# A change to a kernel

A Trainium2 kernel in raw Bass for eight cores. Each change is traced through the code before it is run; then its result is given, and at the end why.

## The inputs

From the reference program:

~~~python
kernel_name = 'mk_seq_postln_d1_jaxref_r4_db0c2b'
~~~

The reference program's inputs, by name, type and shape, before any split over the cores:

~~~text
L0_attn_hidden_states: float32 [2, 2048, 512]
L0_attn_Wq: float32 [512, 512]
L0_attn_bq: float32 [512]
L0_attn_Wk: float32 [256, 512]
L0_attn_bk: float32 [256]
L0_attn_Wv: float32 [256, 512]
L0_attn_bv: float32 [256]
L0_attn_Wo: float32 [512, 512]
L0_attn_bo: float32 [512]
L0_attn_rand_matrix: float32 [16, 32]
L0_ffn_gate_W_packed: int32 [4096, 256]
L0_ffn_gate_scales: float32 [4096, 16]
L0_ffn_up_W_packed: int32 [4096, 256]
L0_ffn_up_scales: float32 [4096, 16]
L0_ffn_down_W_packed: int32 [512, 2048]
L0_ffn_down_scales: float32 [512, 128]
~~~

## The kernel

This version passes the check below. Parts that the changes do not touch are left out, as marked.

~~~python
from contextlib import ExitStack
import concourse.bass as bass
from concourse import mybir
ALU = mybir.AluOpType
ACT = mybir.ActivationFunctionType
AX = mybir.AxisListType
F32 = mybir.dt.float32
F16 = mybir.dt.float16
I32 = mybir.dt.int32
U16 = mybir.dt.uint16
P = 128
CORES = 8
HID = 512
# ... lines 14 to 16 left out
D = HID // HEADS
E = D // 2
BATCH = 2
SEQ = 2048
TOKENS = BATCH * SEQ
MLP = 4096
TB = TOKENS // CORES
QUARTERS = SEQ // TB
TT = TB // P
KT = HID // P
KVW = KV_HEADS * D
QKV = HID + 2 * KVW
HALF_HEADS = HEADS // 2
HALF_ROWS = TB // 2
QK_JOBS = (KVW + HID) // P
JOBS_OF = (range(0, 4), range(4, 6))
NORM_HEADS = KV_HEADS + HEADS
# ... lines 34 to 38 left out
UC = 512
UNIT_KINDS = (("hidden", 0), ("hidden", 1), ("hidden", 2), ("down", 0), ("hidden", 3), ("down", 1))
UPC = len(UNIT_KINDS)
ALL_UNITS = CHUNKS * UPC
UW = 2 * UC
# ... lines 44 to 52 stand in the diff
G_SCALE = X1_SCALE * FFN_SCALE
FP4_BITS = 2.0 ** 14
LN_EPS = 1e-5
NORM_EPS = 1e-6
TWO_PI = 6.283185307179586
HALF_TURN = 3.1415925
ROUND = 1.5 * 2.0 ** 23
GELU_C = 0.7978845608028654
GELU_A = 0.044715
# ... lines 62 to 65 left out
C_SIGN = C_ONES4 + 4
C_BIAS = C_SIGN + 1
C_END = C_BIAS + QK_JOBS
BOTH = ((0, HALF_ROWS), (HALF_ROWS, TB))
STEPS = ([(0, lo, hi) for lo, hi in BOTH] + [(c, 0, TB) for c in range(1, CHUNKS - 1)] +
         [(CHUNKS - 1, lo, hi) for lo, hi in BOTH])
TURNS = [(c, nt, lo, hi) for c, lo, hi in STEPS for nt in range(NT)]
# ... lines 73 to 76 left out
    return max(t for t, (c, _, lo, hi) in enumerate(TURNS) if c == chunk and (row is None or lo <= row < hi))
# ... lines 78 to 81 left out
class Own:
    def __init__(self, eng, sem):
        self.eng, self.sem, self.n = eng, sem, 0
# ... lines 85 to 87 left out
    def wait(self, but=0):
        self.eng.wait_ge(self.sem, self.n - but)
    def done(self, ins):
        self.tick(ins)
        self.wait()
def build(nc, xblk, x_rows, wqkv_d, wo_d, r_d, consts_d, bv_d, bo_d, table_d, codes_d, scales_d, out):
    with ExitStack() as ctx:
        def sb(name, cols, dt=F32):
            return ctx.enter_context(nc.sbuf_tensor(name, [P, cols], dt))
        def sem(name):
            return ctx.enter_context(nc.semaphore(name))
        def carve(t, off, cols, dt=F32):
            size = 2 if t.dtype == F16 else 4
            nbytes = cols * (2 if dt in (F16, U16) else 4)
            v = t[:, off // size:(off + nbytes) // size]
            return v if t.dtype == dt else v.bitcast(dt)
        WCOLS = QKV // 2
        PART = KT * WCOLS
        ZA = sb("zone_a", HALF_HEADS * KV_HEADS * TT * D)
        ZB = sb("zone_b", QK_JOBS * 3 * TB)
        ZC = sb("zone_c", 2 * 2 * PART, F16)
# ... lines 109 to 128 stand in the diff
        MISC = sb("misc", sum(n for _, n in misc_cols))
        part_of, at = {}, 0
        for name, n in misc_cols:
            part_of[name] = MISC[:, at:at + n]
            at += n
        cst, bv, bo, stat = (part_of[n] for n in ("cst", "bv", "bo", "stat"))
        biases, scratch, turns = (part_of[n] for n in ("biases", "scratch", "turns"))
        rdir = part_of["rdir"]
        norms = part_of["norms"].rearrange("p (t n) -> p t n", t=TT)
        score = part_of["score"].rearrange("p (u n) -> p u n", u=UNITS)
# ... lines 139 to 148 stand in the diff
        weights = [W0[:, :], carve(ZA, 0, WBUF, F16), carve(ZB, 0, WBUF, F16)]
        wqkv = ZC[:, :].rearrange("p (c h k n) -> p c h k n", c=2, h=2, k=KT)
        zbuf = carve(ZC, 0, 2 * TB).rearrange("p (b n) -> p b n", b=2)
        gelu = carve(ZC, 8 * TB, 2 * TB).rearrange("p (b n) -> p b n", b=2)
        inter32 = carve(ZC, 16 * TB, 2 * TB).rearrange("p (b n) -> p b n", b=2)
# ... lines 154 to 168 stand in the diff
            base = ((u % UPC) * 2 + half) * UW
            return weights[(u // UPC) % 3][:, base:base + UW]
        def hidden_weight(c, m, kt, half, nt):
            base = (kt % 2) * UC + (kt // 2 * 2 + m) * P
# ... lines 173 to 175 left out
        def two(t, n, cols):
            return t[:, (n % 2) * cols:(n % 2 + 1) * cols]
        def by_nibble(v):
            return v.rearrange("p (n c) -> p n c", n=2)
        bank = [ctx.enter_context(nc.psum_tensor(f"bank{b}", [P, 512], F32))[:, :] for b in range(8)]
        job, value_bank, norm_bank = bank[0:4] + bank[2:4], bank[4:6], bank[6]
        feat = (bank[0:2], bank[7:8])
        row_bank = bank[4:8]
        gate, up, down = bank[0:2], bank[2:4], bank[4:8]
        x_loaded = [sem(f"x_loaded_{k}") for k in range(KT)]
# ... lines 186 to 202 stand in the diff
        feat_ready, feat_used = sem("feat_ready"), sem("feat_used")
        ang_ready = sem("ang_ready")
        dif_ready, dif_ready_pool, dif_used = sem("dif_ready"), sem("dif_ready_pool"), sem("dif_used")
        sin_ready, sin2_ready = sem("sin_ready"), sem("sin2_ready")
# ... lines 207 to 213 stand in the diff
        weight_hi, weight_lo = sem("weight_hi"), sem("weight_lo")
        gate_ready, up_ready = sem("gate_ready"), sem("up_ready")
        gate_squared, z_ready, tanh_ready = sem("gate_squared"), sem("z_ready"), sem("tanh_ready")
        inter_ready, inter_hi, inter_lo = sem("inter_ready"), sem("inter_hi"), sem("inter_lo")
        down_ready = sem("down_ready")
        out_ready, out_written = sem("out_ready"), sem("out_written")
        own_sem, own_dq_sem = sem("vector_own"), sem("vector_own_dequant")
        block = ctx.enter_context(nc.Block())
# ... lines 222 to 231 stand in the diff
            eng.wait_ge(score_ready, half * TT + tt + 1)
            eng.wait_ge(value_used, tt // 2 + 1)
            shape = [P, HALF_HEADS // 2, KV_HEADS, D]
            lo = quarter * (HALF_HEADS // 2)
            hi = lo + HALF_HEADS // 2
            own_nc.tensor_tensor(
                prod[half][:, lo:hi, :, tt, :],
                score[:, half * TT + tt, :].rearrange("p (h g) -> p h g", g=KV_HEADS)[:, lo:hi, :].unsqueeze(3)
                .to_broadcast(shape),
                val[:, tt, :].rearrange("p (g d) -> p g d", d=D).unsqueeze(1).to_broadcast(shape),
                ALU.mult).then_inc(done, 1)
        def difference(eng, own_nc, u, done):
            half, tt = divmod(u, TT)
            eng.wait_ge(ang_ready, tt // 2 + 1 if half == 0 else 3)
            ge(eng, dif_used, u - 3)
            first = KV_HEADS * E if half == 0 else 0
            shape = [P, HALF_HEADS, KV_HEADS, E]
            own_nc.tensor_tensor(
                dif[:, u % 4, :].rearrange("p (h g e) -> p h g e", h=HALF_HEADS, g=KV_HEADS),
                ang[half][:, tt, first:first + HALF_HEADS * E].rearrange("p (h e) -> p h e", e=E).unsqueeze(2)
# ... lines 252 to 259 stand in the diff
            order = [n for step, n in (POOL_ORDER if pool else VECTOR_ORDER) if step == "product"]
            return max(i + 1 for i, n in enumerate(order) if n < below)
        @block.sync
        def _(sp):
            def load_weights(c, k):
                sp.dma_start(wraw[:, c, k, :], wqkv_d[c, k]).then_inc(wraw_loaded[c][k], 16)
            for k in range(KT):
                sp.dma_start(xs[:, k, :], xblk[:, k * TB:(k + 1) * TB]).then_inc(x_loaded[k], 16)
                load_weights(0, k)
            sp.dma_start(cst, consts_d).then_inc(constants_loaded, 16)
            sp.dma_start(rdir, r_d).then_inc(constants_loaded, 16)
            sp.dma_start(TAB[:, :], table_d).then_inc(table_loaded, 16)
            for k in range(KT):
                load_weights(1, k)
            sp.dma_start(bv, bv_d.partition_broadcast(P)).then_inc(biases_loaded, 16)
            sp.dma_start(bo, bo_d.partition_broadcast(P)).then_inc(biases_loaded, 16)
            def load_unit(u):
                ge(sp, c16_ready, u - 1)
                sp.dma_start(two(CODES, u, UC), codes_d[u]).then_inc(codes_loaded[u % 2], 16)
                ge(sp, w32_ready, u - 1)
# ... lines 280 to 290 stand in the diff
                sp.dma_start(out[rt * P:(rt + 1) * P, :], rows[:, rt, :]).then_inc(out_written, 16)
            sp.wait_ge(out_written, 16 * TT)
        @block.gpsimd
        def _(pool):
# ... lines 295 to 305 stand in the diff
                                        ALU.subtract).then_inc(weight_lo, 1)
            def inter_low(t):
                _, nt, lo, hi = TURNS[t]
                pool.wait_ge(inter_hi, t + 1)
                nc.gpsimd.tensor_tensor(inter[:, nt, 1, lo:hi], inter32[:, t % 2, lo:hi], inter[:, nt, 0, lo:hi],
# ... lines 311 to 318 stand in the diff
            for t in range(LAST):
                for step, n in POOL_EARLY.get(t, ()):
                    steps[step](n)
                for u in units_of_turn(t)[:1]:
                    weight_low(u)
                inter_low(t)
                for u in units_of_turn(t)[1:]:
                    weight_low(u)
        @block.scalar
        def _(act):
            def weights_high(c, k):
                act.wait_ge(wraw_loaded[c][k], 16)
                nc.scalar.activation(wqkv[:, c, 0, k, :], wraw[:, c, k, :], ACT.Copy, scale=W_SCALE).then_inc(wqkv_hi, 1)
# ... lines 332 to 340 stand in the diff
                nc.scalar.activation(norms[:, :, heads],
                                     norm_bank[:, 0:TT * NORM_HEADS].rearrange("p (t n) -> p t n", t=TT)[:, :, heads],
                                     ACT.Sqrt).then_inc(norm_ready, 1)
            def sine(u):
                if u in POOL_DIFFERENCES:
                    act.wait_ge(dif_ready_pool, differences_by(True, u + 1))
                else:
                    act.wait_ge(dif_ready, differences_by(False, u + 1))
                nc.scalar.activation(dif[:, u % 4, :], dif[:, u % 4, :], ACT.Sin, scale=HALF_TURN).then_inc(sin_ready, 1)
                act.wait_ge(sin_ready, u + 1)
                nc.scalar.activation(dif[:, u % 4, :], dif[:, u % 4, :], ACT.Square).then_inc(sin2_ready, 1)
            def rescore(u):
# ... lines 353 to 368 stand in the diff
                                     ACT.Copy, scale=X1_SCALE).then_inc(x1_hi, 1)
            def narrow(u):
                act.wait_ge(codes_loaded[u % 2], 16 * (u // 2 + 1))
                ge(act, w32_ready, u - 1)
                nc.scalar.activation(two(C16, u, UC),
                                     two(CODES, u, UC).bitcast(U16).rearrange("p (n two) -> p n two", two=2)[:, :, 0],
                                     ACT.Copy).then_inc(c16_ready, 1)
            def weight_high(u):
# ... lines 377 to 385 left out
                nc.scalar.activation(unit_weights(u, 0), two(W32, u, UW), ACT.Copy).then_inc(weight_hi, 1)
            def gate_square(t):
                _, _, lo, hi = TURNS[t]
                act.wait_ge(gate_ready, t + 1)
                ge(act, inter_ready, t - 1)
                nc.scalar.activation(zbuf[:, t % 2, lo:hi], gate[t % 2][:, lo:hi], ACT.Square,
                                     scale=GELU_A ** 0.5 / G_SCALE).then_inc(gate_squared, 1)
            def tanh(t):
                _, _, lo, hi = TURNS[t]
                act.wait_ge(z_ready, t + 1)
                nc.scalar.activation(zbuf[:, t % 2, lo:hi], zbuf[:, t % 2, lo:hi], ACT.Tanh,
                                     scale=GELU_C / G_SCALE).then_inc(tanh_ready, 1)
            def inter_high(t):
                _, nt, lo, hi = TURNS[t]
                act.wait_ge(inter_ready, t + 1)
                ge(act, down_ready, downs_before(t - NT + 1))
                nc.scalar.activation(inter[:, nt, 0, lo:hi], inter32[:, t % 2, lo:hi], ACT.Copy).then_inc(inter_hi, 1)
            for k in range(KT):
# ... lines 404 to 412 stand in the diff
                for step, n in SCALAR_EARLY.get(t, ()):
                    steps[step](n)
                for u in units_of_turn(t):
                    narrow(u)
                gate_square(t)
                for u in units_of_turn(t - 1):
                    weight_high(u)
                tanh(t)
                for step, n in SCALAR_BETWEEN.get(t, ()):
                    steps[step](n)
                inter_high(t)
        @block.vector
        def _(dve):
            own = Own(dve, own_sem)
            own_dq = Own(dve, own_dq_sem)
            def weights_low(c, k):
                dve.wait_ge(wqkv_hi, c * KT + k + 1)
                nc.vector.scalar_tensor_tensor(wqkv[:, c, 1, k, :], wraw[:, c, k, :], W_SCALE, wqkv[:, c, 0, k, :],
                                               ALU.mult, ALU.subtract).then_inc(wqkv_lo, 1)
# ... lines 432 to 450 stand in the diff
                dve.wait_ge(squared, k + 1)
                for c in range(2):
                    last = nc.vector.scalar_tensor_tensor(ring32[k][:, c * TB:(c + 1) * TB], job[k], biases[:, k:k + 1],
                                                          tab[:, c, :], ALU.add, ALU.mult)
                last.then_inc(rotated, 1)
            def value(pair):
                dve.wait_ge(value_ready, pair + 1)
                nc.vector.scalar_tensor_tensor(
                    val[:, 2 * pair:2 * pair + 2, :], value_bank[pair].rearrange("p (t n) -> p t n", t=2), 1.0 / W_SCALE,
                    bv.unsqueeze(1).to_broadcast([P, 2, KVW]), ALU.mult, ALU.add).then_inc(value_used, 1)
# ... lines 461 to 467 stand in the diff
                bank_ = feat[half][n % 2]
                count = tiles.stop - tiles.start
# ... lines 470 to 473 left out
                own.done(nc.vector.tensor_tensor(
                    mine.rearrange("p (t h e) -> p t h e", t=count, e=E),
                    bank_.rearrange("p (t h e) -> p t h e", t=count, e=E),
                    norms[:, tiles, heads].unsqueeze(3).to_broadcast([P, count, heads.stop - heads.start, E]), ALU.mult))
                own.done(nc.vector.tensor_scalar(turns, mine, ROUND, None, ALU.add))
                nc.vector.scalar_tensor_tensor(mine, turns, ROUND, mine, ALU.subtract, ALU.subtract).then_inc(ang_ready, 1)
                dve.wait_ge(ang_ready, n + 1)
            def scores(u):
# ... lines 482 to 492 stand in the diff
                of_pair = lambda base: stat[:, base + pair.start:base + pair.stop]
                y, t, v4 = of_pair(36), of_pair(40), of_pair(32)
                own.done(nc.vector.tensor_scalar(v4, var, LN_EPS, 4.0, ALU.add, ALU.mult))
                own.tick(nc.vector.tensor_scalar(t.bitcast(I32), v4.bitcast(I32), 1, None, ALU.logical_shift_right))
                own.tick(nc.vector.tensor_scalar(of_pair(44), var, LN_EPS, 16.0, ALU.add, ALU.mult))
                own.wait(but=1)
                own.tick(nc.vector.tensor_scalar(y.bitcast(I32), t.bitcast(I32), -1.0, RSQRT_SEED, ALU.mult, ALU.add))
                own.tick(nc.vector.tensor_scalar(of_pair(48), var, LN_EPS, 64.0, ALU.add, ALU.mult))
                own.wait()
                for v in (48, 44, 32):
                    for rt in pair:
                        y, t = stat[:, 36 + rt:37 + rt], stat[:, 40 + rt:41 + rt]
                        if v != 48:
                            own.wait(but=1)
                        own.tick(nc.vector.tensor_scalar(t, y, y, stat[:, v + rt:v + rt + 1], ALU.mult, ALU.mult))
                    for rt in pair:
                        y, t = stat[:, 36 + rt:37 + rt], stat[:, 40 + rt:41 + rt]
                        own.wait(but=1)
                        own.tick(nc.vector.scalar_tensor_tensor(y, t, -3.0, y, ALU.add, ALU.mult))
            def moments(rt, psum, scale):
                own.done(nc.vector.scalar_tensor_tensor(rows[:, rt, :], psum, scale, rows[:, rt, :], ALU.mult, ALU.add))
                own.done(nc.vector.bn_stats(stat[:, 6 * rt:6 * rt + 6], rows[:, rt, :]))
                nc.vector.memset(scratch, 0.0)
                own.done(nc.vector.bn_aggr(stat[:, 24 + 2 * rt:26 + 2 * rt], stat[:, 6 * rt:6 * rt + 6]))
            def standardise(rt):
# ... lines 518 to 527 stand in the diff
                    own.wait(but=1 - rt % 2)
                    standardise(rt).then_inc(x1_ready, 1)
            def second_moments(half):
                pair = (2 * half, 2 * half + 1)
                for rt in pair:
                    t = last_turn(CHUNKS - 1, rt * P)
                    dve.wait_ge(down_ready, downs_before(t) + rt - TURNS[t][2] // P + 1)
                    own.tick(nc.vector.scalar_tensor_tensor(rows[:, rt, :], down[rt], 1.0 / (INTER_SCALE * FFN_SCALE),
                                                            rows[:, rt, :], ALU.mult, ALU.add))
                for rt in pair:
                    own.wait(but=1)
                    own.tick(nc.vector.bn_stats(stat[:, 6 * rt:6 * rt + 6], rows[:, rt, :]))
                for rt in pair:
                    own.wait(but=1)
                    own.tick(nc.vector.bn_aggr(stat[:, 24 + 2 * rt:26 + 2 * rt], stat[:, 6 * rt:6 * rt + 6]))
                own.wait()
            def second_norm(half):
                inverse_root(half)
                for rt in (2 * half, 2 * half + 1):
                    own.wait(but=1 - rt % 2)
                    standardise(rt).then_inc(out_ready, 1)
            def keep_low(rt):
                dve.wait_ge(x1_hi, rt + 1)
                nc.vector.scalar_tensor_tensor(
                    xt[:, 1, :, rt * P:(rt + 1) * P], row_bank[rt].rearrange("p (k n) -> p k n", k=KT), X1_SCALE,
                    xt[:, 0, :, rt * P:(rt + 1) * P], ALU.mult, ALU.subtract).then_inc(x1_lo, 1)
            def decode(u):
                dve.wait_ge(c16_ready, u + 1)
                ge(dve, w32_ready, u - 1)
                bits = two(BITS, u, UW)
                for nib in range(2):
                    shift = 9 - 4 * nib
                    cols = slice(nib * UC, (nib + 1) * UC)
                    own_dq.tick(nc.vector.tensor_scalar(bits[:, cols], two(C16, u, UC), shift, 0x0E00,
                                                        ALU.logical_shift_left, ALU.bitwise_and))
                    own_dq.tick(nc.vector.tensor_scalar(SIGN[:, cols], two(C16, u, UC), shift + 3, 0x8000,
# ... lines 564 to 566 left out
            def rescale(u):
                own_dq.wait()
                dve.wait_ge(scales_loaded[u % 2], 16 * (u // 2 + 1))
                ge(dve, weight_lo, u - 1)
                nc.vector.scalar_tensor_tensor(
                    by_nibble(two(W32, u, UW)), by_nibble(two(BITS, u, UW).bitcast(F16)), FP4_BITS * FFN_SCALE,
                    two(SCL, u, UC).unsqueeze(1).to_broadcast([P, 2, UC]), ALU.mult, ALU.mult).then_inc(w32_ready, 1)
            def dequantise(u):
                decode(u)
                rescale(u)
# ... lines 577 to 586 stand in the diff
            for t in range(LAST):
                for step, n in VECTOR_EARLY.get(t, ()):
                    steps[step](n)
                _, _, lo, hi = TURNS[t]
# ... lines 591 to 593 left out
                nc.vector.scalar_tensor_tensor(zbuf[:, b, lo:hi], zbuf[:, b, lo:hi], 1.0, gate[b][:, lo:hi],
                                               ALU.add, ALU.mult).then_inc(z_ready, 1)
# ... lines 596 to 598 left out
                own.done(nc.vector.scalar_tensor_tensor(gelu[:, b, lo:hi], zbuf[:, b, lo:hi], 1.0, gate[b][:, lo:hi],
                                                        ALU.add, ALU.mult))
                dve.wait_ge(up_ready, t + 1)
                ge(dve, inter_lo, t - 1)
                nc.vector.scalar_tensor_tensor(inter32[:, b, lo:hi], up[b][:, lo:hi], 0.5 * INTER_SCALE / G_SCALE ** 2,
                                               gelu[:, b, lo:hi], ALU.mult, ALU.mult).then_inc(inter_ready, 1)
# ... lines 605 to 611 left out
        def _(pe):
# ... lines 613 to 620 left out
            def project_heads(part):
                if part == 1:
                    pe.wait_ge(rotated, len(JOBS_OF[0]))
                for kt in range(KT):
                    pe.wait_ge(x_lo, kt + 1)
                    pe.wait_ge(wqkv_lo, part * KT + kt + 1)
                    for k in JOBS_OF[part]:
                        col = (k - JOBS_OF[part].start) * P
                        for a, b in HALVES:
                            last = nc.tensor.matmul(job[k], wqkv[:, part, a, kt, col:col + P], xt[:, b, kt, :],
                                                    start=(kt == 0 and a + b == 0), stop=(kt == KT - 1 and a == 1))
                        if kt == KT - 1:
                            last.then_inc(job_ready, 1)
            def project_values(pair):
                if pair == 0:
                    pe.wait_ge(wqkv_lo, 2 * KT)
                for t in range(2):
                    tile = (2 * pair + t) * P
                    for kt in range(KT):
                        for a, b in HALVES:
                            last = nc.tensor.matmul(value_bank[pair][:, t * KVW:(t + 1) * KVW], xt[:, a, kt, tile:tile + P],
                                                    wqkv[:, 1, b, kt, WCOLS - KVW:],
                                                    start=(kt == 0 and a + b == 0), stop=(kt == KT - 1 and a == 1))
                last.then_inc(value_ready, 1)
            def sum_squares(half):
                for s in JOBS_OF[half]:
                    pe.wait_ge(squared, s + 1)
                    for tt in range(TT):
                        at = tt * NORM_HEADS + 4 * s
                        last = nc.tensor.matmul(norm_bank[:, at:at + 4], squares[:, s, tt * P:(tt + 1) * P],
                                                cst[:, C_ONES4:C_ONES4 + 4], start=True, stop=True)
                last.then_inc(norm_summed, 1)
# ... lines 653 to 670 stand in the diff
                if rt == 0:
                    pe.wait_ge(value_used, 2)
                if rt == 2:
                    pe.wait_ge(norm_ready, 2)
                ge(pe, prod_ready, products_by(False, (rt + 1) * TT))
                ge(pe, prod_ready_pool, products_by(True, (rt + 1) * TT))
                for h in range(KT):
                    for g in range(KV_HEADS):
                        last = nc.tensor.matmul(
                            row_bank[rt].rearrange("p (k h j) -> p k h j", k=KT, h=KT)[:, :, h, :],
                            prod[half][:, quarter * KT + h, g, :, :].rearrange("p t d -> p (t d)"), ident,
                            start=(g == 0), stop=(g == KV_HEADS - 1))
# ... lines 683 to 698 stand in the diff
                for kt in range(KT):
                    lo = (kt // 2) * 2 * P + kt % 2
                    last = nc.tensor.transpose(row_bank[rt][:, kt * P:(kt + 1) * P], rows[:, rt, lo:lo + 2 * P - 1:2], ident)
                last.then_inc(tr_ready, 1)
            def hidden(ps, m, t):
                c, nt, lo, hi = TURNS[t]
                for kt in range(KT):
                    for a, h in HALVES:
                        last = nc.tensor.matmul(ps[:, lo:hi], hidden_weight(c, m, kt, a, nt), xt[:, h, kt, lo:hi],
                                                start=(kt == 0 and a + h == 0), stop=(kt == KT - 1 and a == 1))
                return last
            def down_product(t):
# ... lines 711 to 713 left out
                for rt in range(lo // P, hi // P):
                    for a, h in HALVES:
                        last = nc.tensor.matmul(down[rt], inter[:, nt, a, rt * P:(rt + 1) * P], down_weight(c, nt, h),
                                                start=(c == 0 and nt == 0 and a + h == 0),
                                                stop=(c == CHUNKS - 1 and nt == NT - 1 and a == 1))
                    last.then_inc(down_ready, 1)
            steps = {"warm": warm_up, "keep_warm": keep_warm, "heads": project_heads, "values": project_values, "norms": sum_squares,
                     "directions": directions, "sum": sum_heads, "project_o": project_o, "turn_x1": turn_x1}
            for step, n in TENSOR_ORDER:
                steps[step](n)
            for t in range(LAST):
                for step, n in TENSOR_EARLY.get(t, ()):
                    steps[step](n)
# ... lines 727 to 730 left out
                ge(pe, inter_ready, t - 1)
                hidden(gate[t % 2], 0, t).then_inc(gate_ready, 1)
                hidden(up[t % 2], 1, t).then_inc(up_ready, 1)
                for step, n in TENSOR_BETWEEN.get(t, ()):
                    steps[step](n)
                if t >= 2:
# ... lines 737 to 769 stand in the diff
TENSOR_ORDER = ([("warm", 0), ("heads", 0), ("norms", 0), ("values", 0)] + [("directions", n) for n in range(TT)] +
                [("heads", 1), ("values", 1), ("norms", 1), ("keep_warm", 13)] +
                [("directions", n) for n in range(TT, 2 * TT)] +
                [("sum", 0), ("sum", 1), ("project_o", 0), ("project_o", 1), ("sum", 2), ("turn_x1", 0), ("turn_x1", 1),
                 ("sum", 3), ("project_o", 2)])
# ... lines 775 to 778 left out
for _turn in range(LAST):
    _next = FIRST_UNITS + sum(len(v) for v in UNIT_PLAN.values())
    _count = 0 if _turn < 4 else 1 if _turn < 2 * NT or _turn % 2 else 2
    UNIT_PLAN[_turn] = tuple(range(_next, min(_next + _count, ALL_UNITS)))
ROW_SHAPE = (BATCH, TT, HEADS // TT, QUARTERS, SEQ // HEADS // QUARTERS, HID)
def by_token(a):
    n = a.shape[-1]
    return a.reshape(-1, TB // 16, 4, TT, n).transpose(0, 3, 2, 1, 4).reshape(-1, TB, n)
# ... lines 787 to 799 left out
def kernel(**inputs):
# ... lines 801 to 808 left out
    rt = a["attn_rand_matrix"].T
    rdir = np.zeros((P, 2, 4 * E), np.float32)
# ... lines 811 to 813 left out
    x_rows = x.reshape(ROW_SHAPE).transpose(0, 3, 1, 2, 4, 5).reshape(CORES, TT, P, HID)
    wqkv = np.concatenate([a["attn_Wk"], a["attn_Wq"], a["attn_Wv"]])
    wqkv = wqkv.T.reshape(KT, P, 2, QKV // 2).transpose(2, 0, 1, 3)
    wo = a["attn_Wo"].T.reshape(KT, P, HID).transpose(1, 0, 2).reshape(P, KT * HID)
# ... lines 818 to 850 left out
~~~

## The check

Each version is built for the chip and then run in the instruction-level simulator with its race detector on. The run must end, and the outputs must be finite and agree with the reference within bounds. A version can fail by a data race, a semaphore race, a deadlock, NaN or inf, wrong values, a read of memory that it has not written, or a refusal by the build. The simulator fills memory that was never written with NaN and refuses most reads of bytes that still belong to an earlier tile.

## Change 1, to the kernel above

~~~diff
--- before.py
+++ after.py
@@ -44,9 +44,6 @@
 WBUF = UPC * 2 * UW
 HALVES = ((0, 0), (0, 1), (1, 0))
 W_SCALE = 256.0
-R_SCALE = 64.0
-O_SCALE = 64.0
-BO_SCALE = 128.0
 X1_SCALE = 1024.0
 FFN_SCALE = 256.0
 INTER_SCALE = 0.25
@@ -109,20 +106,18 @@
         ZD = sb("zone_d", 4 * HALF_HEADS * KV_HEADS * E)
         W0 = sb("weights_0", WBUF, F16)
         XT = sb("x_transposed", 2 * KT * TB, F16)
-        WO = sb("wo_halves", 2 * KT * HID, F16)
+        WO = sb("wo_rows", KT * HID)
         XROWS = sb("rows", TT * HID)
         TAB = sb("rotary_table", 2 * TB)
         ANG = sb("angles", TT * NORM_HEADS * E)
         V = sb("values", TT * KVW)
-        OT = sb("o_transposed", 2 * 2 * KT * P, F16)
+        OT = sb("o_transposed", 2 * KT * P)
         CODES = sb("code_ring", 2 * UC, I32)
         SCL = sb("scale_ring", 2 * UC)
         C16 = sb("codes16", 2 * UC, U16)
         BITS = sb("fp4_bits", 2 * UW, U16)
         SIGN = sb("fp4_sign", UW, U16)
         W32 = sb("weights32", 2 * UW)
-        R16 = sb("directions_halves", 2 * 2 * 4 * E, F16)
-        BOH = sb("bo_halves", 2 * HID + P, F16)
         misc_cols = (("cst", C_END), ("rdir", 2 * 4 * E), ("bv", KVW), ("bo", HID), ("norms", TT * NORM_HEADS),
                      ("score", UNITS * HALF_HEADS * KV_HEADS), ("stat", 56), ("biases", QK_JOBS), ("scratch", 1),
                      ("turns", 2 * FIRST_HEADS * E))
@@ -139,10 +134,8 @@
         ident = cst[:, C_IDENT:C_IDENT + P]
         wraw = carve(ZA, 0, 2 * PART).rearrange("p (c k n) -> p c k n", c=2, k=KT)
         xs = carve(ZA, 8 * PART, KT * TB).rearrange("p (k n) -> p k n", k=KT)
-        woraw = XROWS[:, :]
         ring32 = ([carve(ZA, at, 2 * TB) for at in (0, 8 * TB, 8 * PART, 8 * PART + 8 * TB)] +
                   [carve(ZC, at, 2 * TB) for at in (0, 8 * TB)])
-        ring = carve(ZB, 0, QK_JOBS * 4 * TB, F16).rearrange("p (s h c n) -> p s h c n", s=QK_JOBS, h=2, c=2)
         squares = carve(ZB, QK_JOBS * 8 * TB, QK_JOBS * TB).rearrange("p (s n) -> p s n", s=QK_JOBS)
         prod = [carve(z, 0, HALF_HEADS * KV_HEADS * TT * D).rearrange("p (h g t d) -> p h g t d", h=HALF_HEADS,
                                                                     g=KV_HEADS, t=TT) for z in (ZA, ZB)]
@@ -154,15 +147,14 @@
         dif = ZD[:, :].rearrange("p (u n) -> p u n", u=4)
         inter = carve(ZD, 0, NT * 2 * TB, F16).rearrange("p (s h n) -> p s h n", s=NT, h=2)
         xt = XT[:, :].rearrange("p (h k n) -> p h k n", h=2, k=KT)
-        wo = WO[:, :].rearrange("p (h k n) -> p h k n", h=2, k=KT)
+        wo = WO[:, :].rearrange("p (k n) -> p k n", k=KT)
         rows = XROWS[:, :].rearrange("p (t n) -> p t n", t=TT)
         tab = TAB[:, :].rearrange("p (c n) -> p c n", c=2)
         first_angles = TT * FIRST_HEADS * E
         ang = [ANG[:, 0:first_angles].rearrange("p (t n) -> p t n", t=TT),
                ANG[:, first_angles:].rearrange("p (t n) -> p t n", t=TT)]
         val = V[:, :].rearrange("p (t n) -> p t n", t=TT)
-        ot = OT[:, :].rearrange("p (b s k n) -> p b s k n", b=2, s=2, k=KT)
-        r16 = R16[:, :].rearrange("p (h c n) -> p h c n", h=2, c=2)
+        ot = OT[:, :].rearrange("p (b n) -> p b n", b=2)
         def head_slice(half):
             return slice(0, FIRST_HEADS) if half == 0 else slice(FIRST_HEADS, NORM_HEADS)
         def unit_weights(u, half):
@@ -186,17 +178,14 @@
         wraw_loaded = [[sem(f"wraw_loaded_{c}_{k}") for k in range(KT)] for c in range(2)]
         constants_loaded, table_loaded = sem("constants_loaded"), sem("table_loaded")
         biases_loaded = sem("out_biases_loaded")
-        woraw_loaded, rows_loaded = sem("woraw_loaded"), sem("rows_loaded")
+        wo_loaded, rows_loaded, rows_biased = sem("wo_loaded"), sem("rows_loaded"), sem("rows_biased")
         codes_loaded = [sem(f"codes_loaded_{b}") for b in range(2)]
         scales_loaded = [sem(f"scales_loaded_{b}") for b in range(2)]
         zeroed = sem("zeroed")
         x_hi, x_lo = sem("x_hi"), sem("x_lo")
         wqkv_hi, wqkv_lo = sem("wqkv_hi"), sem("wqkv_lo")
-        wo_hi, wo_scaled, wo_lo = sem("wo_hi"), sem("wo_scaled"), sem("wo_lo")
-        prepared, directions_hi, directions_lo = sem("prepared"), sem("directions_hi"), sem("directions_lo")
-        bo_hi, bo_lo = sem("bo_hi"), sem("bo_lo")
+        prepared = sem("prepared")
         job_ready, rotated = sem("job_ready"), sem("rotated")
-        ring_hi, ring_lo, ring_lo_pool = sem("ring_hi"), sem("ring_lo"), sem("ring_lo_pool")
         value_ready, value_used = sem("value_ready"), sem("value_used")
         squared = sem("squared")
         norm_summed, norm_ready, norm_used = sem("norm_summed"), sem("norm_ready"), sem("norm_inverted")
@@ -207,7 +196,7 @@
         score_ready = sem("score_ready")
         prod_ready, prod_ready_pool = sem("prod_ready"), sem("prod_ready_pool")
         sum_ready = sem("sum_ready")
-        ot_hi, ot_lo = sem("ot_hi"), sem("ot_lo")
+        ot_ready = sem("ot_ready")
         att_ready, x1_ready, tr_ready = sem("att_ready"), sem("x1_ready"), sem("tr_ready")
         x1_hi, x1_lo = sem("x1_hi"), sem("x1_lo")
         c16_ready, w32_ready = sem("c16_ready"), sem("w32_ready")
@@ -222,10 +211,6 @@
         def ge(eng, semaphore, value):
             if value > 0:
                 eng.wait_ge(semaphore, value)
-        def ring_low(eng, own_nc, k, done):
-            eng.wait_ge(ring_hi, k + 1)
-            own_nc.tensor_tensor(ring[:, k, 1, :, :].rearrange("p c n -> p (c n)"), ring32[k],
-                                 ring[:, k, 0, :, :].rearrange("p c n -> p (c n)"), ALU.subtract).then_inc(done, 1)
         def products(eng, own_nc, n, done):
             rt, tt = divmod(n, TT)
             half, quarter = divmod(rt, 2)
@@ -252,8 +237,6 @@
                 .to_broadcast(shape),
                 ang[0][:, tt, 0:KV_HEADS * E].rearrange("p (g e) -> p g e", e=E).unsqueeze(1).to_broadcast(shape),
                 ALU.subtract).then_inc(done, 1)
-        def low_rings(jobs, by_pool):
-            return sum(1 for k in range(jobs) if (k in POOL_RINGS) == by_pool)
         def differences_by(pool, below):
             return sum(1 for u in range(below) if (u in POOL_DIFFERENCES) == pool)
         def products_by(pool, below):
@@ -280,11 +263,9 @@
                 sp.dma_start(two(SCL, u, UC), scales_d[u]).then_inc(scales_loaded[u % 2], 16)
             load_unit(0)
             load_unit(1)
-            sp.dma_start(woraw, wo_d).then_inc(woraw_loaded, 16)
+            sp.dma_start(WO[:, :], wo_d).then_inc(wo_loaded, 16)
+            sp.dma_start(rows, x_rows.rearrange("t p n -> p t n")).then_inc(rows_loaded, 16)
             for u in range(2, ALL_UNITS):
-                if u == 2:
-                    sp.wait_ge(wo_lo, 2)
-                    sp.dma_start(rows, x_rows.rearrange("t p n -> p t n")).then_inc(rows_loaded, 16)
                 load_unit(u)
             for rt in range(TT):
                 sp.wait_ge(out_ready, rt + 1)
@@ -295,11 +276,11 @@
             def x_low(k):
                 pool.wait_ge(x_hi, k + 1)
                 nc.gpsimd.tensor_tensor(xt[:, 1, k, :], xs[:, k, :], xt[:, 0, k, :], ALU.subtract).then_inc(x_lo, 1)
-            def wo_low(half):
-                pool.wait_ge(wo_scaled, 1)
-                cols = slice(half * KT * HID // 2, (half + 1) * KT * HID // 2)
-                nc.gpsimd.tensor_tensor(WO[:, KT * HID:][:, cols], woraw[:, cols], WO[:, cols],
-                                        ALU.subtract).then_inc(wo_lo, 1)
+            def rows_bias(rt):
+                if rt == 0:
+                    pool.wait_ge(biases_loaded, 16 * 2)
+                    pool.wait_ge(rows_loaded, 16)
+                nc.gpsimd.tensor_tensor(rows[:, rt, :], rows[:, rt, :], bo, ALU.add).then_inc(rows_biased, 1)
             def weight_low(u):
                 pool.wait_ge(weight_hi, u + 1)
                 nc.gpsimd.tensor_tensor(unit_weights(u, 1), two(W32, u, UW), unit_weights(u, 0),
@@ -311,8 +292,7 @@
                                         ALU.subtract).then_inc(inter_lo, 1)
             for k in range(KT):
                 x_low(k)
-            steps = {"dif": lambda u: difference(pool, nc.gpsimd, u, dif_ready_pool), "wlo": weight_low, "wo_low": wo_low,
-                     "ring_low": lambda k: ring_low(pool, nc.gpsimd, k, ring_lo_pool),
+            steps = {"dif": lambda u: difference(pool, nc.gpsimd, u, dif_ready_pool), "wlo": weight_low, "rows_bias": rows_bias,
                      "product": lambda n: products(pool, nc.gpsimd, n, prod_ready_pool)}
             for step, n in POOL_ORDER:
                 steps[step](n)
@@ -332,9 +312,6 @@
             def square(k):
                 act.wait_ge(job_ready, k + 1)
                 nc.scalar.activation(squares[:, k, :], job[k], ACT.Square, bias=biases[:, k:k + 1]).then_inc(squared, 1)
-            def ring_high(k):
-                act.wait_ge(rotated, k + 1)
-                nc.scalar.activation(ring[:, k, 0, :, :].rearrange("p c n -> p (c n)"), ring32[k], ACT.Copy).then_inc(ring_hi, 1)
             def root(half):
                 act.wait_ge(norm_summed, half + 1)
                 heads = head_slice(half)
@@ -353,16 +330,10 @@
                 act.wait_ge(dif_used, u + 1)
                 nc.scalar.activation(score[:, u, :], score[:, u, :], ACT.Copy, bias=float(GROUP * E / D),
                                      scale=-2.0 * GROUP / D).then_inc(score_ready, 1)
-            def wo_high(_):
-                act.wait_ge(woraw_loaded, 16)
-                nc.scalar.activation(WO[:, 0:KT * HID], woraw, ACT.Copy, scale=W_SCALE).then_inc(wo_hi, 1)
-                act.wait_ge(wo_hi, 1)
-                nc.scalar.activation(woraw, woraw, ACT.Copy, scale=W_SCALE).then_inc(wo_scaled, 1)
-            def turned_high(rt):
+            def turned(rt):
                 act.wait_ge(sum_ready, rt + 1)
                 ge(act, att_ready, rt - 1)
-                nc.scalar.activation(ot[:, rt % 2, 0, :, :].rearrange("p k n -> p (k n)"), row_bank[rt], ACT.Copy,
-                                     scale=O_SCALE).then_inc(ot_hi, 1)
+                nc.scalar.activation(ot[:, rt % 2, :], row_bank[rt], ACT.Copy).then_inc(ot_ready, 1)
             def keep_high(rt):
                 act.wait_ge(tr_ready, rt + 1)
                 nc.scalar.activation(xt[:, 0, :, rt * P:(rt + 1) * P], row_bank[rt].rearrange("p (k n) -> p k n", k=KT),
@@ -404,9 +375,9 @@
                 act.wait_ge(x_loaded[k], 16)
                 nc.scalar.activation(xt[:, 0, k, :], xs[:, k, :], ACT.Copy).then_inc(x_hi, 1)
                 weights_high(0, k)
-            steps = {"square": square, "ring_high": ring_high, "root": root, "sine": sine, "rescore": rescore, "wo_high": wo_high,
-                     "turned_high": turned_high, "keep_high": keep_high, "narrow": narrow, "whi": weight_high,
-                     "weights_high": lambda k: weights_high(1, k), "prepared": lambda _: act.wait_ge(prepared, 1)}
+            steps = {"square": square, "root": root, "sine": sine, "rescore": rescore, "turned": turned,
+                     "keep_high": keep_high, "narrow": narrow, "whi": weight_high,
+                     "weights_high": lambda k: weights_high(1, k), "prepared": lambda _: act.wait_ge(prepared, 2)}
             for step, n in SCALAR_ORDER:
                 steps[step](n)
             for t in range(LAST):
@@ -432,19 +403,9 @@
             def prepare(_):
                 dve.wait_ge(constants_loaded, 16 * 2)
                 nc.vector.tensor_scalar(biases, cst[:, C_BIAS:C_END], W_SCALE, None, ALU.mult).then_inc(prepared, 1)
-                own.done(nc.vector.tensor_scalar(rdir[:, 4 * E:], rdir[:, 4 * E:], cst[:, C_SIGN:C_SIGN + 1], None, ALU.mult))
-                nc.vector.tensor_scalar(R16[:, 0:8 * E], rdir, R_SCALE, None, ALU.mult).then_inc(directions_hi, 1)
-                dve.wait_ge(directions_hi, 1)
-                nc.vector.scalar_tensor_tensor(R16[:, 8 * E:], rdir, R_SCALE, R16[:, 0:8 * E],
-                                               ALU.mult, ALU.subtract).then_inc(directions_lo, 1)
-                dve.wait_ge(prepared, 1)
-            def out_bias(_):
-                dve.wait_ge(biases_loaded, 16 * 2)
-                nc.vector.memset(BOH[0:1, 2 * HID:], O_SCALE * W_SCALE / BO_SCALE)
-                nc.vector.tensor_scalar(BOH[0:1, 0:HID], bo[0:1, :], BO_SCALE, None, ALU.mult).then_inc(bo_hi, 1)
-                dve.wait_ge(bo_hi, 1)
-                nc.vector.scalar_tensor_tensor(BOH[0:1, HID:2 * HID], bo[0:1, :], BO_SCALE, BOH[0:1, 0:HID],
-                                               ALU.mult, ALU.subtract).then_inc(bo_lo, 1)
+                nc.vector.tensor_scalar(rdir[:, 4 * E:], rdir[:, 4 * E:], cst[:, C_SIGN:C_SIGN + 1], None,
+                                        ALU.mult).then_inc(prepared, 1)
+                dve.wait_ge(prepared, 2)
             def rotate(k):
                 if k == 0:
                     dve.wait_ge(table_loaded, 16)
@@ -461,7 +422,7 @@
             def norm_inverse(half):
                 dve.wait_ge(norm_ready, half + 1)
                 r = norms[:, :, head_slice(half)]
-                own.done(nc.vector.tensor_scalar(r, r, NORM_EPS * W_SCALE, TWO_PI * R_SCALE, ALU.max, ALU.mult))
+                own.done(nc.vector.tensor_scalar(r, r, NORM_EPS * W_SCALE, TWO_PI, ALU.max, ALU.mult))
                 nc.vector.reciprocal(r, r).then_inc(norm_used, 1)
             def normalise(n):
                 half, tiles = (0, slice(2 * n, 2 * n + 2)) if n < 2 else (1, slice(0, TT))
@@ -482,11 +443,6 @@
                 dve.wait_ge(sin2_ready, u + 1)
                 nc.vector.tensor_reduce(score[:, u, :], dif[:, u % 4, :].rearrange("p (n e) -> p n e", e=E),
                                         AX.X, ALU.add).then_inc(dif_used, 1)
-            def turned_low(rt):
-                dve.wait_ge(ot_hi, rt + 1)
-                nc.vector.scalar_tensor_tensor(ot[:, rt % 2, 1, :, :].rearrange("p k n -> p (k n)"), row_bank[rt], O_SCALE,
-                                               ot[:, rt % 2, 0, :, :].rearrange("p k n -> p (k n)"),
-                                               ALU.mult, ALU.subtract).then_inc(ot_lo, 1)
             def inverse_root(half):
                 pair = range(2 * half, 2 * half + 2)
                 var = stat[:, 24:32].rearrange("p (t two) -> p t two", two=2)[:, pair.start:pair.stop, 1]
@@ -518,10 +474,9 @@
                 return nc.vector.tensor_scalar(rows[:, rt, :], rows[:, rt, :], stat[:, 24 + 2 * rt:25 + 2 * rt],
                                                stat[:, 36 + rt:37 + rt], ALU.subtract, ALU.mult)
             def add_attention(rt):
-                if rt == 0:
-                    dve.wait_ge(rows_loaded, 16)
+                dve.wait_ge(rows_biased, rt + 1)
                 dve.wait_ge(att_ready, rt + 1)
-                moments(rt, row_bank[rt], 1.0 / (O_SCALE * W_SCALE))
+                moments(rt, row_bank[rt], 1.0)
             def first_norm(half):
                 inverse_root(half)
                 for rt in (2 * half, 2 * half + 1):
@@ -577,10 +532,9 @@
             nc.vector.memset(W0[:, 0:TB], 0.0).then_inc(zeroed, 1)
             steps = {"rotate": rotate, "value": value, "norm_inverse": norm_inverse, "norm": normalise, "scores": scores,
                      "product": lambda n: products(dve, nc.vector, n, prod_ready), "prepare": prepare,
-                     "dif": lambda u: difference(dve, nc.vector, u, dif_ready), "out_bias": out_bias,
-                     "ring_low": lambda k: ring_low(dve, nc.vector, k, ring_lo),
+                     "dif": lambda u: difference(dve, nc.vector, u, dif_ready),
                      "weights_low_0": lambda k: weights_low(0, k), "weights_low_1": lambda k: weights_low(1, k),
-                     "turned_low": turned_low, "add": add_attention, "ln": first_norm,
+                     "add": add_attention, "ln": first_norm,
                      "keep_low": keep_low, "dq": dequantise, "ln2_moments": second_moments, "ln2": second_norm}
             for step, n in VECTOR_ORDER:
                 steps[step](n)
@@ -653,18 +607,16 @@
             def directions(n):
                 half, tt = divmod(n, TT)
                 if tt == 0:
-                    pe.wait_ge(directions_lo, 1)
-                    ge(pe, ring_lo, low_rings(JOBS_OF[half].stop, False))
-                    ge(pe, ring_lo_pool, low_rings(JOBS_OF[half].stop, True))
+                    pe.wait_ge(prepared, 2)
+                    pe.wait_ge(rotated, JOBS_OF[half].stop)
                 width = 4 * E * len(JOBS_OF[half])
                 per_bank = 512 // width
                 for s in JOBS_OF[half]:
                     at = (tt % per_bank) * width + (s - JOBS_OF[half].start) * 4 * E
                     for c in range(2):
-                        for a, b in HALVES:
-                            last = nc.tensor.matmul(feat[half][tt // per_bank][:, at:at + 4 * E],
-                                                    ring[:, s, a, c, tt * P:(tt + 1) * P], r16[:, b, c, :],
-                                                    start=(c == 0 and a + b == 0), stop=(c == 1 and a == 1))
+                        last = nc.tensor.matmul(feat[half][tt // per_bank][:, at:at + 4 * E],
+                                                ring32[s][:, c * TB + tt * P:c * TB + (tt + 1) * P],
+                                                rdir[:, c * 4 * E:(c + 1) * 4 * E], start=c == 0, stop=c == 1)
                 last.then_inc(feat_ready, 1)
             def sum_heads(rt):
                 half, quarter = divmod(rt, 2)
@@ -683,16 +635,11 @@
                 last.then_inc(sum_ready, 1)
             def project_o(rt):
                 if rt == 0:
-                    pe.wait_ge(wo_lo, 2)
-                    pe.wait_ge(bo_lo, 1)
-                pe.wait_ge(ot_lo, rt + 1)
+                    pe.wait_ge(wo_loaded, 16)
+                pe.wait_ge(ot_ready, rt + 1)
                 for kt in range(KT):
-                    for a, h in HALVES:
-                        nc.tensor.matmul(row_bank[rt], ot[:, rt % 2, a, kt, :], wo[:, h, kt, :],
-                                         start=(kt == 0 and a + h == 0), stop=False)
-                for half in range(2):
-                    last = nc.tensor.matmul(row_bank[rt], BOH[0:1, 2 * HID:], BOH[0:1, half * HID:(half + 1) * HID],
-                                            start=False, stop=half == 1)
+                    last = nc.tensor.matmul(row_bank[rt], ot[:, rt % 2, kt * P:(kt + 1) * P], wo[:, kt, :],
+                                            start=kt == 0, stop=kt == KT - 1)
                 last.then_inc(att_ready, 1)
             def turn_x1(rt):
                 pe.wait_ge(x1_ready, rt + 1)
@@ -737,33 +684,29 @@
                     down_product(t - 2)
             down_product(LAST - 2)
             down_product(LAST - 1)
-POOL_RINGS = (0, 1, 4)
 POOL_DIFFERENCES = (1, 2, 3, 4, 5, 6)
-POOL_ORDER = [("ring_low", 0), ("ring_low", 1), ("dif", 1), ("dif", 2), ("dif", 3), ("product", 0), ("product", 1),
-              ("ring_low", 4), ("product", 6), ("wo_low", 0), ("dif", 4), ("dif", 5), ("dif", 6), ("wo_low", 1),
+POOL_ORDER = [("dif", 1), ("dif", 2), ("dif", 3), ("product", 0), ("product", 1),
+              ("product", 6), ("rows_bias", 0), ("rows_bias", 1), ("dif", 4), ("dif", 5), ("dif", 6), ("rows_bias", 2), ("rows_bias", 3),
               ("product", 8), ("product", 12), ("product", 9), ("product", 10), ("product", 13), ("product", 14),
               ("product", 15), ("wlo", 0), ("wlo", 1), ("wlo", 2), ("wlo", 3), ("wlo", 4)]
 POOL_EARLY = {1: [("wlo", 5)]}
 SCALAR_ORDER = ([("weights_high", k) for k in range(KT)] + [("prepared", 0)] +
-                [("square", 0), ("square", 1), ("square", 2), ("ring_high", 0), ("square", 3), ("ring_high", 1),
-                 ("ring_high", 2), ("ring_high", 3), ("root", 0), ("wo_high", 0), ("sine", 0), ("sine", 1),
+                [("square", 0), ("square", 1), ("square", 2), ("square", 3), ("root", 0), ("sine", 0), ("sine", 1),
                  ("rescore", 0), ("square", 4), ("square", 5), ("sine", 2), ("rescore", 1), ("sine", 3),
-                 ("rescore", 2), ("ring_high", 4), ("ring_high", 5), ("rescore", 3), ("root", 1), ("narrow", 0),
-                 ("narrow", 1), ("sine", 4), ("turned_high", 0), ("sine", 5), ("rescore", 4), ("sine", 6), ("sine", 7),
-                 ("rescore", 5), ("turned_high", 1), ("rescore", 6), ("rescore", 7), ("whi", 0), ("narrow", 2),
-                 ("whi", 1), ("narrow", 3), ("keep_high", 0), ("keep_high", 1), ("turned_high", 2), ("whi", 2),
-                 ("narrow", 4), ("turned_high", 3), ("whi", 3), ("narrow", 5), ("whi", 4)])
+                 ("rescore", 2), ("rescore", 3), ("root", 1), ("narrow", 0),
+                 ("narrow", 1), ("sine", 4), ("turned", 0), ("sine", 5), ("rescore", 4), ("sine", 6), ("sine", 7),
+                 ("rescore", 5), ("turned", 1), ("rescore", 6), ("rescore", 7), ("whi", 0), ("narrow", 2),
+                 ("whi", 1), ("narrow", 3), ("keep_high", 0), ("keep_high", 1), ("turned", 2), ("whi", 2),
+                 ("narrow", 4), ("turned", 3), ("whi", 3), ("narrow", 5), ("whi", 4)])
 SCALAR_EARLY = {1: [("whi", 5)]}
 SCALAR_BETWEEN = {2: [("keep_high", 2), ("keep_high", 3)]}
 VECTOR_ORDER = ([("weights_low_0", k) for k in range(KT)] + [("prepare", 0)] + [("weights_low_1", k) for k in range(KT)] +
                 [("rotate", k) for k in range(4)] +
-                [("ring_low", 2), ("ring_low", 3), ("norm_inverse", 0), ("out_bias", 0), ("norm", 0), ("dif", 0), ("norm", 1),
+                [("norm_inverse", 0), ("norm", 0), ("dif", 0), ("norm", 1),
                  ("value", 0), ("scores", 0), ("scores", 1), ("rotate", 4), ("rotate", 5), ("scores", 2), ("value", 1),
-                 ("scores", 3), ("product", 2), ("ring_low", 5), ("product", 3), ("norm_inverse", 1), ("norm", 2),
-                 ("product", 4), ("product", 5), ("product", 7), ("dif", 7), ("scores", 4), ("turned_low", 0),
-                 ("dq", 0), ("scores", 5), ("scores", 6), ("scores", 7), ("turned_low", 1), ("product", 11), ("dq", 1),
-                 ("add", 0), ("add", 1), ("ln", 0), ("dq", 2), ("keep_low", 0), ("keep_low", 1), ("turned_low", 2),
-                 ("dq", 3), ("turned_low", 3), ("dq", 4), ("dq", 5)])
+                 ("scores", 3), ("product", 2), ("product", 3), ("norm_inverse", 1), ("norm", 2),
+                 ("product", 4), ("product", 5), ("product", 7), ("dif", 7), ("scores", 4), ("dq", 0), ("scores", 5), ("scores", 6), ("scores", 7), ("product", 11), ("dq", 1),
+                 ("add", 0), ("add", 1), ("ln", 0), ("dq", 2), ("keep_low", 0), ("keep_low", 1), ("dq", 3), ("dq", 4), ("dq", 5)])
 VECTOR_EARLY = {0: [("add", 2)], 1: [("add", 3)], 2: [("ln", 1)],
                 3: [("keep_low", 2), ("keep_low", 3)], LAST - 1: [("ln2_moments", 0)],
                 LAST: [("ln2", 0), ("ln2_moments", 1), ("ln2", 1)]}
~~~

### Trace

1. Hunks in order.
 - Constants: R_SCALE, O_SCALE and BO_SCALE go.
 - Buffers: `WO` becomes fp32 `KT * HID`, `OT` becomes fp32 `2 * KT * P`, and `R16` and `BOH` go.
 - Views: `woraw` and `ring` go, and `wo`, `ot` lose their half axis.
 - Semaphores: the high/low pairs for wo, directions, bo, ring and ot go. `wo_loaded`, `rows_biased` and `ot_ready` are new.
 - Helpers: `ring_low` and `low_rings` go.
 - SP: wo goes to `WO`, and rows are loaded before unit 2 with no wait.
 - Pool: `rows_bias` replaces `wo_low`.
 - ACT: `ring_high` and `wo_high` go, `turned` writes fp32, and `prepared` is awaited at 2.
 - DVE: `prepare` shrinks; `out_bias` and `turned_low` go. `norm_inverse` loses R_SCALE, and `add_attention` waits on `rows_biased` with scale 1.0.
 - PE: `directions` reads `ring32` and `rdir` (banks 0, 1, 7), and `project_o` uses one fp32 product per kt (banks 4 to 7).
 - Order tables: the matching steps are removed or renamed.

2. Shapes and space. HID = 512, KT = 4, TB = 512, TT = 4; QK_JOBS = 6 gives KVW = 256. Four heads per job give D = 32, E = 16. Old `WO` was 4096 F16 = 8192 bytes and the new one is 2048 fp32 = 8192. `OT` stays 4096 bytes. Two buffers vanish, so space shrinks.

3. Do the scales still cancel? Features were R_SCALE·W_SCALE·q·r, divided by norm·TWO_PI·R_SCALE. Both R_SCALE factors are gone. The attention PSUM was O_SCALE·W_SCALE times the product, and it is now unscaled with factor 1.0. `bo` once entered through the PSUM and now enters through `rows[:, rt, :] + bo`, over the same 512 columns. The arithmetic agrees.

4. `directions` operands. `ring32[s][:, c * TB + tt * P: ...]` is [128, 128] fp32, and `rdir[:, c * 4 * E:(c + 1) * 4 * E]` is [128, 64] fp32. Output is 64 columns. Groups run one after another with `start=c == 0`. Clearing bits of finished groups does no harm, since the Trainium skill's PSUM page says only the bits are cleared, not the data. `rdir` is written by DMA (wait 32) and its second half is rewritten in `prepare`. Two DVE increments bring `prepared` to 2, and ACT and PE wait for 2. Closed.

5. Bank 0 was job 0, read by ACT `square(0)` and DVE `rotate(0)`. PE waits `rotated` >= 4, and each rotate first waits `squared` >= k + 1. Both readers are finished. For half 1 the wait is 6 and the output is bank 7. Closed.

6. Does a product overwrite `ring32` while PE still reads it? `ring32[0]` and `[1]` lie in zone A bytes 0 to 8191, `[2]` and `[3]` at 16384 to 24575. Product 0 writes zone A bytes 0 to 16383, and `directions(3)` reads `ring32[0]`. Product 0 needs `score_ready` >= 1, hence `dif_used` >= 1, hence `scores(0)`, which DVE issues after `norm 1`. That step reads the features of tiles 2 and 3, so it must follow `directions(3)`. Its own feat wait is in left-out lines that the change does not touch. `ring32[4]` and `[5]` lie in zone C bytes 0 to 8191. `norm 2` needs their directions, and the FFN buffers of that zone come later. No new overlap appears.

7. `project_o`: `ot[:, rt % 2, kt * P:(kt + 1) * P]` is [128, 128] and `wo[:, kt, :]` is [128, 512], filling one bank. `turned(rt)` has read the bank before `ot_ready` counts rt + 1. Reuse at rt = 2 waits `att_ready` >= 1, and at rt = 3 waits 2. Closed.

8. Rows. The SP load no longer shares XROWS with raw wo, so it needs no earlier wait. Pool waits `biases_loaded` 32 and `rows_loaded` 16 before `rows_bias(0)`, and all four calls follow on the same engine, each core keeping its own partitions. DVE waits `rows_biased` >= rt + 1. Both bias DMAs share a semaphore, but 32 is the full sum. Closed.

9. Cycles? Pool `rows_bias` waits only on SP DMAs that precede any `c16_ready` wait. Pool `dif 4` waits `ang_ready` >= 3, from DVE `norm 2`. That needs `rotate` 4 and 5, whose `square` 4 and 5 ACT issues after `rescore 0`. DVE gives `scores 0` before `rotate 4`. No loop shows.

10. The waits that went with removed blocks. `ring_low` took `ring_hi` away, answered in step 5. `wo_low` took `wo_scaled`, answered by `wo_loaded`. `out_bias` held `dve.wait_ge(biases_loaded, 16 * 2)`. That semaphore counts two loads: `sp.dma_start(bv, ...)` and `sp.dma_start(bo, ...)`. Who else on DVE reads either? `value(pair)` does: `dve.wait_ge(value_ready, pair + 1)` and then `bv.unsqueeze(1).to_broadcast([P, 2, KVW])`. Its own wait is not on the bias load. In the old VECTOR_ORDER `("out_bias", 0)` stood before `("value", 0)`, so it covered the read of `bv`. It is now gone.

11. Is there an indirect order from the `bv` DMA to `value(0)`?
 - `value_ready` comes from PE `project_values(0)`, which waits `wqkv_lo` >= 8. That stems from `wraw_loaded[1][k]`, DMAs issued before `bv`.
 - DVE's other earlier waits are `constants_loaded`, `table_loaded`, `squared`, `norm_ready`, `ang_ready`, and the feature wait. None derives from `biases_loaded`.
 - The other wait on it is Pool's `rows_bias(0)`, placed after products 0, 1 and 6. Product 0 waits `value_used` >= 1, which `value(0)` itself gives, so Pool's wait lies after the read.
 - Sharing SP's queue does not help. The Trainium skill's page "DMA: Bandwidth & Descriptors" says completion is not FIFO per issuing engine and only the full semaphore count shows that data landed.
 The DMA write of `bv` and the DVE read in `value(0)` are unordered. `value(1)` adds no wait on the load either.

12. What shows first? The `bv` load is issued early, and much compute precedes `value(0)`, so the bytes have probably landed and the numbers are probably right. The ordering is missing on every schedule, and the race detector looks for exactly that. A read of unwritten bytes would need a very late DMA. The one reservation is the left-out part of `normalise`, whose natural content is the feature wait; the printed lines hold no bias wait on DVE. Arithmetic, banks, space and progress all closed, so the forecast is a data race on `bv` between the SP load and the DVE `value` step.

Verdict before the run: it fails with a data race (chance of passing: 5 in 100).

### Result

The version failed with a data race.

~~~text
RaceCondition: Single-core race (core 0)
READ(misc) without proper synchronization with prior op WRITE(misc) that updates out_biases_loaded to 16, but this READ only waited on out_biases_loaded >= 0. The prior op is SDMA packets on HWDGE queue of SP (qSPDynamicHW) engines 0,1,2,3,4,5,6,7,8,9,10,11,12,13,14,15 (#15 on engine 0).
Prior Instruction I-67 :  SP DMACopy out=[dt.float32@misc_set+267:[[2218, 128], [1, 256]]] in=[dt.float32@bv_set:[[0, 128], [1, 256]]] queue=qSPDynamicHW mode=Copy oob_is_err=True cce_op=AluOpType.bypass single_packet=False ant_dge_precooked=True  update:S[out_biases_loaded]+=16
Current Instruction I-1232 : DVE TensorScalarPtr wait:S[value_ready]>=1 out=[dt.float32@values_set:[[1024, 128], [1, 512]]] in=[dt.float32@bank4_set:[[512, 128], [1, 512]], 0.00390625, dt.float32@misc_set+267:[[2218, 128], [0, 2], [1, 256]]] op0=AluOpType.mult reverse0=False op1=AluOpType.add reverse1=False apply_transpose=False is_tensor_scalar_addr=False is_scalar_tensor_tensor=True is_tensor_tensor_scan=False negate_second_output=False  update:S[value_used]++1
~~~

## Trying a fix

Step 11 found it. I-67 is the `bv` load, adding 16 to `out_biases_loaded`; I-1232 is `value(0)`, waiting only on `value_ready`. The count waited on was 0. `value` must wait for 32, since `bv` and `bo` share the count; `value(1)` follows on DVE.

~~~diff
--- before.py
+++ after.py
@@ -416,4 +416,6 @@
                 last.then_inc(rotated, 1)
             def value(pair):
+                if pair == 0:
+                    dve.wait_ge(biases_loaded, 16 * 2)
                 dve.wait_ge(value_ready, pair + 1)
                 nc.vector.scalar_tensor_tensor(
~~~

Only the two bias loads raise this semaphore, so 32 means that both have landed before DVE reads `bv`. SP issues them without a wait before either, so no cycle arises. Pool's wait already covers `bo`, and the removed `out_bias` made the same wait on DVE. No space changes. The remaining risk is a second fault in the fp32 path that this race hid, perhaps one resting on left-out lines. Chance of passing: 90 in 100.

The patched version passed the check.

The pass confirms that DVE's missing bias wait was the reported fault, and the check found no second fault behind it; the patched version was not run on a chip. The patch cures the fault and keeps the whole change. It makes `value(0)` wait for `bo` too, which it does not read; the removed `out_bias` did the same. Separate semaphores would avoid that. The printed code shows no other place to mend.

## Why change 1 failed

In the passing kernel `("out_bias", 0)` preceded `("value", 0)` in `VECTOR_ORDER`, and its wait on DVE protected the read. The change left such a wait only in Pool's `rows_bias(0)`. DVE waits for what follows it only after `value(0)`, directly first in `add_attention(0)`.

The deciding rule, in the Trainium skill's "DMA: Bandwidth & Descriptors", is that only the full completion count shows the data landed. A chip has the same missing order; wrong values would need a late load (not run).

The trace in hindsight. Steps 10 and 11 decided it. The list of earlier DVE waits in step 11 is incomplete: it omits `wqkv_hi` in `weights_low`, `prepared` in `prepare`, `norm_used` in `normalise`, and DVE's own semaphore. `wqkv_hi` derives from `wraw_loaded` and the other three from DVE itself, so none derives from `biases_loaded` and the conclusion stands.

Step 6 has a false detail: "Product 0 writes zone A bytes 0 to 16383". With `tt` = 0 it writes 4 × 8 runs of 32 fp32, 4096 bytes strided inside that span. The closure stands.

Step 12 left a doubt about the left-out lines of `normalise`; the message's `>= 0` settles that no bias wait was there. The feature wait that step 6 used also lies in left-out lines. The patched version leaves the lines behind steps 2 to 9 as they were, and it passed.

To carry over. When a step is deleted from an engine's order, list each wait it held and check every later read that relied on it, on that engine or on one ordered behind it, of any buffer loaded under the same semaphore, here `bv` beside `bo`. The same wait moved to another engine protects the old reader only if that reader waits, directly or through other engines, for something that comes after the moved wait.
